# A change to a kernel

A Trainium2 kernel in raw Bass for eight cores. Each change is traced through the code before it is run; then its result is given, and at the end why.

## The inputs

From the reference program:

~~~python
kernel_name = 'mk_prb_d1_jaxref_2048_f175f1'
def setup_inputs(seed: int = 0):
    np.random.seed(seed)
    _w = jnp.asarray
    def _L0_attn_setup():
        import jax, jax.numpy as jnp
        import numpy as np
        D_MODEL = 2048
        D_INNER = 4096
        LN_EPS = 1e-05
        key = jax.random.key(seed)
        k1, k2, k3, k4 = jax.random.split(key, 4)
        B, S = (2, 4096)
        x = jax.random.normal(k1, (B, S, D_MODEL), dtype=jnp.float32)
        gamma = jnp.ones((D_MODEL,), dtype=jnp.float32)
        beta = jnp.zeros((D_MODEL,), dtype=jnp.float32)
        W_in = jax.random.normal(k2, (2 * D_INNER, D_MODEL), dtype=jnp.float32) * 0.02
        W_out = jax.random.normal(k3, (D_MODEL, D_INNER), dtype=jnp.float32) * 0.02
        dt_min, dt_max = (0.001, 0.1)
        dt = jax.random.uniform(k4, (D_INNER,), dtype=jnp.float32) * (dt_max - dt_min) + dt_min
        return {'x': x, 'gamma': gamma, 'beta': beta, 'W_in': W_in, 'W_out': W_out, 'dt': dt}
    _L0_attn_in = _L0_attn_setup()
    def _L0_ffn_setup():
        import jax, jax.numpy as jnp
        import numpy as np
        ZERO_POINT = 128.0
        def _dequant(wq, scale):
            return (wq.astype(jnp.float32) - ZERO_POINT) * scale[:, None]
        key = jax.random.key(seed)
        ks = jax.random.split(key, 7)
        H, I = (2048, 8192)
        B, S = (2, 2048)
        hidden_state = jax.random.normal(ks[0], (B, S, H), dtype=jnp.float32)
        gate_w = jax.random.randint(ks[1], (I, H), 0, 256, dtype=jnp.int32)
        up_w = jax.random.randint(ks[2], (I, H), 0, 256, dtype=jnp.int32)
        down_w = jax.random.randint(ks[3], (H, I), 0, 256, dtype=jnp.int32)
        gate_scale = jax.random.uniform(ks[4], (I,), dtype=jnp.float32) * 0.02
        up_scale = jax.random.uniform(ks[5], (I,), dtype=jnp.float32) * 0.02
        down_scale = jax.random.uniform(ks[6], (H,), dtype=jnp.float32) * 0.02
        return {'hidden_state': hidden_state, 'gate_w': gate_w, 'gate_scale': gate_scale, 'up_w': up_w, 'up_scale': up_scale, 'down_w': down_w, 'down_scale': down_scale}
    _L0_ffn_in = _L0_ffn_setup()
    _d = {
        "L0_attn_x": _L0_attn_in["x"],
        "L0_attn_gamma": _L0_attn_in["gamma"],
        "L0_attn_beta": _L0_attn_in["beta"],
        "L0_attn_W_in": _L0_attn_in["W_in"],
        "L0_attn_W_out": _L0_attn_in["W_out"],
        "L0_attn_dt": _L0_attn_in["dt"],
        "L0_ffn_gate_w": _L0_ffn_in["gate_w"],
        "L0_ffn_gate_scale": _L0_ffn_in["gate_scale"],
        "L0_ffn_up_w": _L0_ffn_in["up_w"],
        "L0_ffn_up_scale": _L0_ffn_in["up_scale"],
        "L0_ffn_down_w": _L0_ffn_in["down_w"],
        "L0_ffn_down_scale": _L0_ffn_in["down_scale"],
    }
    _x0 = _d["L0_attn_x"]
    _d["L0_attn_x"] = jax.random.normal(jax.random.fold_in(jax.random.key(seed), 1), (16, 2048, 2048), dtype=_x0.dtype)
    del _x0
    return _d
~~~

## The kernel

This version passes the check below. Parts that the changes do not touch are left out, as marked.

~~~python
import numpy as np
from contextlib import ExitStack
import concourse.bass as bass
import concourse.mybir as mybir
import concourse.bass_utils as _bu
from concourse.bass_utils import run_bass_kernel_spmd
_orig_run_command = _bu.run_command
def _run_command_ldwopt(argv, **kwargs):
    argv = [a.replace("--enable-ldw-opt=false", "--enable-ldw-opt=true")
            if isinstance(a, str) else a for a in argv]
    return _orig_run_command(argv, **kwargs)
if _bu.run_command is not _run_command_ldwopt:
# ... lines 13 to 18 left out
AX = mybir.AxisListType
D = 2048
DI = 4096
II = 8192
TPC = 4096
TILE = 1024
NT = TPC // TILE
EPS = 1e-5
H = 512
BANK = {5: 0, 3: 0, 6: 0, 2: 1, 4: 1, 7: 1, 1: 2}
FIRST = (2, 5, 1)
ORDER = (2, 5, 1, 4, 3, 7, 6)
# ... lines 31 to 82 left out
    kind, _, hc = UNITS[u]
    return kind in "bd" and (t > 1 or (t == 1 and hc < 4))
def stored(t, u):
    kind, _, hc = UNITS[u]
    return kind in "bd" and ((t == 0 and hc < 4) or (t == 1 and hc >= 4))
# ... lines 88 to 137 left out
N_GU = counts("gu")
N_G = counts("g")
def upto(table, G):
    t, gi = divmod(G, NG)
    return table[-1] * t + table[gi]
# ... lines 143 to 147 left out
def build():
    nc = bass.Bass("TRN2", target_bir_lowering=False)
    x_td = nc.dram_tensor("x_td", [TPC, D], F32, kind="ExternalInput")
    x_dt = nc.dram_tensor("x_dt", [D, TILE], F32, kind="ExternalInput")
    x_ln = nc.dram_tensor("x_ln", [NT - 1, 32, 128, 512], F32, kind="ExternalInput")
    w_a = nc.dram_tensor("w_a", [32, 128, 4096], F32, kind="ExternalInput")
    w_b = nc.dram_tensor("w_b", [16, 128, 4096], F32, kind="ExternalInput")
    w_c = nc.dram_tensor("w_c", [64, 128, 4096], I32, kind="ExternalInput")
    w_d = nc.dram_tensor("w_d", [32, 128, 4096], I32, kind="ExternalInput")
    gamma_pm = nc.dram_tensor("gamma_pm", [128, 16], F32, kind="ExternalInput")
    beta_pm = nc.dram_tensor("beta_pm", [128, 16], F32, kind="ExternalInput")
    sg_pm = nc.dram_tensor("sg_pm", [128, 64], F32, kind="ExternalInput")
    su_pm = nc.dram_tensor("su_pm", [128, 64], F32, kind="ExternalInput")
    sd_pm = nc.dram_tensor("sd_pm", [128, 16], F32, kind="ExternalInput")
    dt_pm = nc.dram_tensor("dt_pm", [128, 32], F32, kind="ExternalInput")
    out_dt = nc.dram_tensor("out_dt", [D, TPC], F32, kind="ExternalOutput")
    w_scr = nc.dram_tensor("w_scr", [len(BD_SLOT), 128, 1024], BF16)
# ... lines 165 to 171 stand in the diff
            return st.enter_context(nc.semaphore(name))
        def sems(name, n):
            return [sem(f"{name}{j}") for j in range(n)]
        def sb(name, shape, dt_):
            return st.enter_context(nc.sbuf_tensor(name, shape, dt_))
        p_m = sem("p_m")
        s_dtl = sem("s_dtl")
# ... lines 179 to 192 stand in the diff
        v_base0 = sem("v_base0")
        a_aff = sem("a_aff")
        a_stg = sem("a_stg")
        s_st = sem("s_st")
# ... lines 197 to 203 stand in the diff
        s_lo = sems("s_lo", 2)
        g_sub = sem("g_sub")
# ... lines 206 to 208 left out
        a_lo = sems("a_lo", 2)
        s_raw = sems("s_raw", R_RAW)
# ... lines 211 to 213 left out
        s_wst = sems("s_wst", R_W)
        s_wl = sems("s_wl", R_W)
        s_x = sems("s_x", 4)
        v_xs = sem("v_xs")
        s_base = sems("s_base", 8)
        s_ost = sems("s_ost", 8)
# ... lines 220 to 230 left out
        v_x3 = sem("v_x3")
        g_a = sem("g_a")
# ... lines 233 to 239 stand in the diff
        sgc = sb("sgc", [128, 64], F32)
        suc = sb("suc", [128, 64], F32)
        sdc = sb("sdc", [128, 16], F32)
        dtw = sb("dtw", [128, 32], F32)
        dts = sb("dts", [128, 4], F32)
        X = sb("X", [128, 7 * 4096], BF16)
        acc = sb("acc", [128, 16 * TILE], F32)
        hop = sb("hop", [128, 4 * 7 * H], BF16)
        W = sb("W", [128, R_W * 1024], BF16)
        raw = sb("raw", [128, R_RAW * 4096], BF16)
# ... lines 250 to 255 stand in the diff
        ln_n = LN[:, 1280:1792]
        ln_o = [LN[:, 1792:2048].bitcast(BF16), LN[:, 2048:2304].bitcast(BF16)]
        st_buf = LN[:, 768:1792]
        bst = LN[:, 1792:1984]
        mv = LN[:, 1984:2000]
        st3 = LN[:, 2000:2024]
        ve = LN[:, 2024:2032]
        nt_ = LN[:, 2032:2040]
        def xt_chunk(c):
            src = X[:, c * 4096:(c + 1) * 4096] if c < 7 else hop[:, 0:4096]
# ... lines 266 to 276 stand in the diff
        def half(buf, h):
            return buf.rearrange("p (k n) -> p k n", k=2)[:, :, h * H:(h + 1) * H]
        def both(row):
            return row.unsqueeze(1).broadcast_to([128, 2, H])
        XB = (2, 6, 7, 5)
        def xsum(m, c):
            return 4 * (1, 4, 3, 7, 6).index(m) + c + 1
        def xop(m, kt, n=1):
            return X[:, (m - 1) * 4096 + kt * H:(m - 1) * 4096 + (kt + n) * H]
        def hopm(q, m):
            o = (q * 7 + m - 1) * H
            return hop[:, o:o + H]
        def bank(G, m):
            b = BANK[m]
            return ps[G % 2][:, b * H:(b + 1) * H]
        def tmp(G, j):
            o = ((G % 2) * 2 + j) * H
            return T[:, o:o + H]
        def accq(hc, r, c):
            o = (hc + 8 * r) * TILE + c * H
            return acc[:, o:o + H]
        def blk4(j):
            return sgb[:, j * H:(j + 1) * H]
# ... lines 300 to 303 left out
            return raw[:, o:o + 1024]
        def pair_of(G):
# ... lines 306 to 311 stand in the diff
                    for i in range(3):
                        mm = e.matmul(srow(r, c // 4)[:, (c % 4) * 128:(c % 4 + 1) * 128],
# ... lines 314 to 324 stand in the diff
                    if by == "load":
                        e.wait_ge(s_wl[ring], count)
# ... lines 327 to 330 left out
                    if kind == "z" and n == 0:
                        if m in XB[::3] and t == 0:
                            e.wait_ge(a_aff, 32)
                        elif m in XB[::3]:
                            e.wait_ge(s_x[XB.index(m)], 16 * 2 * t)
                        else:
                            e.wait_ge(v_xs, 20 * 2 * t + xsum(m, 3))
                    elif kind == "p" and n == 0:
                        if m in XB[::3]:
# ... lines 340 to 349 stand in the diff
                        e.wait_ge(v_x3, G - 1)
                    elif m == 1 and G >= 2:
# ... lines 352 to 354 left out
                    elif m == 3 and kind in "zgpu":
                        e.wait_ge(v_u, upto(N_AC, G))
                    elif m == 3:
                        e.wait_ge(a_s5, upto(N_L, G))
                    elif m == 7 and kind in "zp":
                        e.wait_ge(a_y2, upto(N_ZP, G))
                    elif m == 7:
                        e.wait_ge(v_y2, upto(N_O, G))
                    elif m == 6 and kind in "zp":
                        e.wait_ge(a_x2, upto(N_ZP, G))
                    elif m == 6:
                        e.wait_ge(v_x2, upto(N_O, G))
                    w0 = ring * 1024 + half * H
                    for kt in range(nk):
                        mov = xop(m, kt) if kind in "zgpu" else hopm(kt, m)
                        mm = e.matmul(bank(G, m), W[:, w0 + kt * 128:w0 + (kt + 1) * 128], mov,
                                      start=(kt == 0 and m in FIRST), stop=(kt == nk - 1),
# ... lines 372 to 378 stand in the diff
            for kp in range(8):
                for k in (kp, kp + 8):
# ... lines 381 to 396 stand in the diff
                e.wait_ge(a_fill, A_UPTO[N])
                e.dma_start(w_scr[BD_SLOT[n]], wslot(N)).then_inc(s_wst[N % R_W], 16)
# ... lines 399 to 404 left out
            def load_x(t, which, last):
                for j in (0, 3, 2, 1):
                    m = XB[j]
                    e.wait_ge(p_m, mdone(last, m))
                    e.dma_start(X[:, (m - 1) * 4096:m * 4096], x_scr[t, which][j]).then_inc(s_x[j], 16)
            def store_out(t, hc):
                e.wait_ge(v_x3, NG * t + GI[("d", 7, hc)] + 1)
                for r in range(2):
                    k = hc + 8 * r
                    e.dma_start(out_dt[k * 128:(k + 1) * 128, t * TILE:(t + 1) * TILE],
                                acc[:, k * TILE:(k + 1) * TILE]).then_inc(s_ost[hc], 16)
            def load_base(t, hc):
                e.wait_ge(s_ost[hc], 32 * t)
                for r in range(2):
                    k = hc + 8 * r
                    e.dma_start(acc[:, k * TILE:(k + 1) * TILE], base_scr[t, k]).then_inc(s_base[hc], 16)
            def load_stat(t, i):
# ... lines 422 to 424 left out
                e.dma_start(st_buf, x_td[r0:r0 + 128, (i % 2) * 1024:(i % 2 + 1) * 1024]).then_inc(s_st, 16)
# ... lines 426 to 433 left out
            def store_ln(t, c, which):
                sbk, kp = divmod(c, 8)
# ... lines 436 to 439 left out
            def store_base(t, c):
                sbk, kp = divmod(c, 8)
                e.wait_ge(g_lb, 32 * t + c + 1)
                dst = base_scr[t + 1].rearrange("(k2 k) p (h s n) -> k p k2 h s n", k2=2, h=2, s=4)
                src = ln_x.rearrange("p (k h n) -> p k h n", k=2, h=2)
                for k2 in range(2):
                    e.dma_start(dst[kp, :, k2, :, sbk, :], src[:, k2]).then_inc(s_lb, 16)
            nxt_st = nxt_ld = 0
            for t in range(NT):
                more = t + 1 < NT
                for i, (gi, m) in enumerate(PROD):
# ... lines 451 to 460 left out
                    while nxt_st < NT * NSLOT and free_at(nxt_st) + 3 <= NM * t + i:
# ... lines 462 to 465 left out
                    if m == 2:
# ... lines 467 to 470 left out
                            load_base(t, 6)
                            load_base(t, 7)
# ... lines 473 to 482 stand in the diff
                        if kind == "u" and more:
                            store_base(t, n)
                            store_ln(t, n, 1)
                        if kind == "d" and n == 7:
                            if hc == 0 and more:
# ... lines 488 to 494 left out
                    elif m == 1:
                        if kind == "z" and n == 0 and t > 0:
                            store_out(t - 1, 6)
# ... lines 498 to 505 stand in the diff
            store_out(NT - 1, 6)
            store_out(NT - 1, 7)
            for h in range(8):
                e.wait_ge(s_ost[h], 32 * NT)
        def pool(e):
            def load_raw(f):
# ... lines 512 to 517 left out
                if kind in "zg":
                    src = w_a[2 * n + (kind == "g")]
                elif kind in "pu":
                    src = w_c[2 * n + (kind == "u")]
                elif kind == "b":
                    src = w_b[4 * n + hc // 2]
                else:
# ... lines 525 to 534 stand in the diff
            def ln_part1(t, c):
                LU = 32 * t + c
                e.wait_ge(s_lnx, 16 * (LU + 1 + LU // 8 + 1))
                mu, rs = ln_row[:, 0:256], ln_row[:, 256:512]
                n2 = ln_n.rearrange("p (k n) -> p k n", k=2)
                if LU:
                    e.wait_ge(a_lo[0], LU)
                e.tensor_tensor(n2, ln_x.rearrange("p (k n) -> p k n", k=2),
                                mu.unsqueeze(1).broadcast_to([128, 2, 256]), ALU.subtract).then_inc(g_sub, 1)
                e.wait_ge(g_sub, LU + 1)
                e.tensor_tensor(n2, n2, rs.unsqueeze(1).broadcast_to([128, 2, 256]), ALU.mult).then_inc(g_n1, 1)
                e.wait_ge(g_n1, LU + 1)
                e.tensor_tensor(ln_x, ln_x, ln_n, ALU.add).then_inc(g_lb, 1)
            def ln_part2(t, c):
                LU = 32 * t + c
                n2 = ln_n.rearrange("p (k n) -> p k n", k=2)
                e.wait_ge(a_lo[1], LU + 1)
                e.tensor_tensor(n2, n2, ln_row[:, 512:768].unsqueeze(1).broadcast_to([128, 2, 256]),
                                ALU.mult).then_inc(g_n2, 1)
            nxt = R_RAW
            for t in range(NT):
                more = t + 1 < NT
                for i, (gi, m) in enumerate(PROD):
                    kind, n, hc = SEQ[gi]
                    G = NG * t + gi
                    while nxt < len(FORMED):
                        tp, up = FORMED[nxt - R_RAW]
                        if free_at(tp * NSLOT + U_LAST[up]) + 2 > NM * t + i:
# ... lines 563 to 570 stand in the diff
                        e.wait_ge(a_s5, upto(N_L, G))
                        e.tensor_tensor(tmp(G, 0), tmp(G, 0), tmp(G, 1), ALU.add).then_inc(g_u, 1)
                    elif m == 1 and kind in "bd":
# ... lines 574 to 578 left out
                        else:
                            e.wait_ge(a_v, 2 * upto(N_D, G))
                            v0, v1 = tmp(G, 0), tmp(G, 1)
                        a11, a22 = accq(hc, 0, 0), accq(hc, 1, 1)
                        e.tensor_tensor(a11, a11, v0, ALU.add).then_inc(g_a, 1)
# ... lines 584 to 593 stand in the diff
                e.wait_ge(v_var, n + 1)
                t3 = st3[:, 8:16] if n % 2 == 0 else st3[:, 16:24]
# ... lines 596 to 614 stand in the diff
                        k = kp + 8 * k2
# ... lines 616 to 623 stand in the diff
                if LU:
                    e.wait_ge(s_lo[1], 16 * LU)
                e.activation(ln_o[1], ln_n, AF.Copy).then_inc(a_lo[1], 1)
            def ln_affine(t, c):
# ... lines 628 to 631 left out
                for k2 in range(2):
                    k = c % 8 + 8 * k2
                    ins = e.activation(ln_o[0][:, k2 * 256:(k2 + 1) * 256], ln_n[:, k2 * 256:(k2 + 1) * 256],
                                       AF.Identity, bias=bet[:, k:k + 1], scale=gam[:, k:k + 1])
                ins.then_inc(a_lo[0], 1)
            nf = 0
            nc_ = 0
            def a_fills(upto_m):
                nonlocal nf
                while nf < NT * NSLOT and free_at(nf) <= upto_m:
# ... lines 642 to 648 left out
            def piece(N, t, u, h, gi, m):
# ... lines 650 to 656 left out
                src = rawb(f, 0 if m == 3 else 3)
                dst = wslot(N)
                if kind in "bd":
                    o = (SEQ[gi][2] - hc) * H
                    src, dst = src[:, o:o + H], dst[:, h * H:(h + 1) * H]
                if kind in "zgb":
                    e.activation(dst, src, AF.Copy).then_inc(a_fill, 1)
                else:
                    e.wait_ge(a_conv, 2 * INT_UPTO[f])
                    e.activation(dst, src, AF.Copy, bias=-128.0 if m == 3 else 128.0).then_inc(a_fill, 1)
            def conv(upto_m):
                nonlocal nc_
                while nc_ < len(FORMED):
# ... lines 670 to 672 left out
                    if UNITS[u][0] in "pud":
                        e.wait_ge(s_raw[nc_ % R_RAW], 16 * (nc_ // R_RAW + 1))
                        for b in (3, 1):
                            e.activation(rawb(nc_, b), rawb(nc_, b), AF.Copy, bias=-256.0).then_inc(a_conv, 1)
                    nc_ += 1
            for t in range(NT):
                for i, (gi, m) in enumerate(PROD):
                    kind, n, hc = SEQ[gi]
                    G = NG * t + gi
                    P = pair_of(G) if kind in "zgpu" else 0
                    s0 = 1.0 if kind == "z" else sgc[:, n:n + 1]
                    s1 = 1.0 if kind == "z" else sgc[:, n + 32:n + 33]
# ... lines 685 to 691 stand in the diff
                            e.wait_ge(a_sg, 2 * upto(N_ZP, G - 2))
                        e.wait_ge(p_m, mdone(G, 2))
                        e.activation(tmp(G, 0), bank(G, 2), AF.Copy).then_inc(a_s2, 1)
                    elif m == 5 and kind in "bd":
                        e.wait_ge(p_m, mdone(G, 5))
                        e.activation(tmp(G, 1), bank(G, 5), AF.Copy).then_inc(a_s5, 1)
                    elif m == 1 and kind == "d":
                        e.wait_ge(v_v, G + 1)
                        e.activation(tmp(G, 0), tmp(G, 1), AF.Copy, scale=sd0).then_inc(a_v, 1)
                        e.wait_ge(a_v, 2 * upto(N_D, G) - 1)
# ... lines 702 to 709 stand in the diff
                        e.wait_ge(p_m, mdone(G, 3))
                        e.activation(blk4(0), bank(G, 3), AF.Silu, scale=s0).then_inc(a_x2, 1)
                    elif m == 7 and kind in "zp":
                        e.wait_ge(v_y3, G + 1)
                        e.activation(blk4(3), tmp(G, 1), AF.Silu, scale=s0).then_inc(a_sg, 1)
                    elif m == 6 and kind in "zp":
                        e.wait_ge(v_x3, G + 1)
                        e.activation(blk4(2), tmp(G, 0), AF.Silu, scale=s1).then_inc(a_sg, 1)
                    elif kind == "g" and m in (4, 3, 7, 6):
                        if m == 4:
                            e.wait_ge(v_y2, upto(N_O, G))
# ... lines 721 to 727 stand in the diff
                        else:
# ... lines 729 to 737 stand in the diff
        def dve(e):
            def newton(rsb, veb):
                e.reciprocal(rsb, rsb)
                e.drain()
                e.tensor_mul(nt_[:, :], rsb, rsb)
                e.drain()
                e.tensor_mul(nt_[:, :], nt_[:, :], veb)
                e.drain()
                e.tensor_scalar(nt_[:, :], nt_[:, :], -0.5, 1.5, ALU.mult, ALU.add)
                e.drain()
                e.tensor_mul(rsb, rsb, nt_[:, :])
                e.drain()
            mean = mv[:, :].rearrange("p (c s) -> p c s", s=2)[:, :, 0]
            var = mv[:, :].rearrange("p (c s) -> p c s", s=2)[:, :, 1]
            mu_, rs_, r2_ = st3[:, 0:8], st3[:, 8:16], st3[:, 16:24]
            def stats1(n):
# ... lines 754 to 756 left out
                e.drain()
                e.tensor_scalar(ve[:, :], var, EPS, None, ALU.add).then_inc(v_var, 1)
            def stats2(n):
# ... lines 760 to 762 left out
                e.drain()
                e.tensor_mul(ve[:, :], ve[:, :], var)
                e.drain()
                e.tensor_scalar(ve[:, :], ve[:, :], EPS, None, ALU.add).then_inc(v_var, 1)
# ... lines 767 to 799 stand in the diff
                while nfill < NT * NSLOT and free_at(nfill) <= upto_m:
                    t, n = divmod(nfill, NSLOT)
# ... lines 802 to 807 left out
            def piece(N, t, u, h, gi, m):
# ... lines 809 to 824 left out
                if m == 1:
                    e.tensor_tensor(dst, b11, b22, ALU.add).then_inc(v_fill, 1)
                elif m == 2:
                    e.tensor_tensor(dst, b21, b22, ALU.add).then_inc(v_fill, 1)
                elif m == 5:
                    e.tensor_tensor(dst, b11, b12, ALU.add).then_inc(v_fill, 1)
                elif m == 6:
                    e.tensor_tensor(dst, b21, b11, ALU.subtract).then_inc(v_fill, 1)
# ... lines 833 to 835 left out
            for kp in range(8):
                xb = xnt[kp % 2]
# ... lines 838 to 845 left out
                for h in range(2):
                    e.wait_ge(v_sub, 2 * kp + h + 1)
                    e.tensor_tensor(half(xb, h), half(xb, h), both(srow(1, h)), ALU.mult).then_inc(v_xn, 1)
                if kp:
                    e.wait_ge(a_aff, 4 * kp)
                for h in range(2):
                    e.wait_ge(v_xn, 2 * kp + h + 1)
                    e.tensor_tensor(half(x2t, h), half(xb, h), both(srow(2, h)), ALU.mult).then_inc(v_xr, 1)
                for k2 in range(2):
                    a = xk[:, k2, :]
                    e.tensor_tensor(a, a, xb[:, k2 * TILE:(k2 + 1) * TILE], ALU.add).then_inc(v_base0, 1)
            def x_sum(s, j):
                m, c = (1, 4, 3, 7, 6)[j // 4], j % 4
                def x(op):
                    return xop(op, 2 * c, 2)
                if s == 0:
                    e.wait_ge(a_aff, 32)
                elif m == 1:
                    e.wait_ge(s_x[0], 16 * s)
                    e.wait_ge(s_x[3], 16 * s)
                elif m == 4:
                    e.wait_ge(s_x[2], 16 * s)
                else:
                    e.wait_ge(s_x[1], 16 * s)
                if m == 1:
                    e.tensor_tensor(x(1), x(2), x(5), ALU.add).then_inc(v_xs, 1)
                elif m == 4:
                    e.tensor_tensor(x(4), x(7), x(2), ALU.subtract).then_inc(v_xs, 1)
                elif m == 3:
                    e.tensor_tensor(x(3), x(6), x(5), ALU.subtract).then_inc(v_xs, 1)
                elif m == 7:
                    e.wait_ge(v_xs, 20 * s + xsum(4, c))
                    e.tensor_tensor(x(7), x(7), x(5), ALU.add).then_inc(v_xs, 1)
                else:
                    e.wait_ge(v_xs, 20 * s + xsum(3, c))
                    e.tensor_tensor(x(6), x(2), x(6), ALU.add).then_inc(v_xs, 1)
# ... lines 882 to 893 stand in the diff
                return e.scalar_tensor_tensor(a, p, sdc[:, col:col + 1], a, ALU.mult, ALU.add)
            e.wait_ge(v_base0, 16)
            e.drain()
            for t in range(NT):
                more = t + 1 < NT
                for i, (gi, m) in enumerate(PROD):
# ... lines 900 to 902 left out
                    A, B = tmp(G, 0), tmp(G, 1)
                    if kind in "bd":
                        a11, a12, a21, a22 = (accq(hc, r, c) for r in range(2) for c in range(2))
                        L = upto(N_L, G)
                        if kind == "b" and n == 0 and t > 0 and m == 2:
                            e.wait_ge(s_base[hc], 32 * t)
                        if m == 1:
                            e.wait_ge(g_u, L)
                            e.wait_ge(p_m, mdone(G, 1))
                            e.tensor_tensor(B, bank(G, 1), A, ALU.subtract).then_inc(v_v, 1)
# ... lines 913 to 922 left out
                        elif m == 6:
# ... lines 924 to 926 left out
                            if kind == "b" and n == 3 and more:
                                if hc == 0:
                                    stats1(t + 1)
                                elif hc == 2:
# ... lines 931 to 951 stand in the diff
                    if m == 5:
                        e.wait_ge(a_s2, G + 1)
                        e.wait_ge(p_m, mdone(G, 5))
                        e.tensor_tensor(A, bank(G, 5), A, ALU.add).then_inc(v_u, 1)
                    elif m == 1:
                        e.wait_ge(v_u, upto(N_AC, G))
                        e.wait_ge(p_m, mdone(G, 1))
                        e.tensor_tensor(A, bank(G, 1), A, ALU.subtract).then_inc(v_v, 1)
                    elif m == 4:
                        if kind == "g":
                            e.wait_ge(p_m, mdone(G, 4))
                            e.tensor_scalar(h21, bank(G, 4), 15.0, -15.0, ALU.min, ALU.max).then_inc(v_y2, 1)
                        elif kind == "u":
                            e.wait_ge(a_y2, P + 1)
                            e.wait_ge(p_m, mdone(G, 4))
                            e.scalar_tensor_tensor(h21, bank(G, 4), w1, z21, ALU.mult, ALU.mult).then_inc(v_y2, 1)
                    elif m == 3:
                        if kind == "g":
                            e.wait_ge(p_m, mdone(G, 3))
                            e.tensor_scalar(h12, bank(G, 3), 15.0, -15.0, ALU.min, ALU.max).then_inc(v_x2, 1)
                        elif kind == "u":
                            e.wait_ge(a_x2, P + 1)
                            e.wait_ge(p_m, mdone(G, 3))
                            e.scalar_tensor_tensor(h12, bank(G, 3), w0, z12, ALU.mult, ALU.mult).then_inc(v_x2, 1)
                    elif m == 7:
                        e.wait_ge(v_v, G + 1)
                        e.wait_ge(p_m, mdone(G, 7))
                        e.tensor_tensor(B, bank(G, 7), A, ALU.add).then_inc(v_y3, 1)
                        if kind == "g":
                            e.wait_ge(v_y3, G + 1)
# ... lines 982 to 1018 stand in the diff
                        for j in range(2):
                            o = (c * 4 + 2 * hf + j) * 6
# ... lines 1021 to 1047 left out
        hc, ne = a.shape[:2]
# ... lines 1049 to 1075 left out
def kernel(**inputs):
# ... lines 1077 to 1080 left out
    parts = []
# ... lines 1082 to 1084 left out
    return np.concatenate(parts, axis=0)
~~~

## The check

Each version is built for the chip and then run in the instruction-level simulator with its race detector on. The run must end, and the outputs must be finite and agree with the reference within bounds. A version can fail by a data race, a semaphore race, a deadlock, NaN or inf, wrong values, a read of memory that it has not written, or a refusal by the build. The simulator fills memory that was never written with NaN and refuses most reads of bytes that still belong to an earlier tile.

## Change 1, to the kernel above

~~~diff
--- before.py
+++ after.py
@@ -165,7 +165,6 @@
     x_scr = nc.dram_tensor("x_scr", [NT, 2, 4, 128, 4096], BF16)
     base_scr = nc.dram_tensor("base_scr", [NT, 16, 128, TILE], F32)
     rows_scr = nc.dram_tensor("rows_scr", [NT, 4, 3, 2, 128], F32)
-    dt_scr = nc.dram_tensor("dt_scr", [2, 128], F32)
     st = ExitStack()
     with st:
         def sem(name):
@@ -179,14 +178,14 @@
         s_cst = sem("s_cst")
         s_xt = sems("s_xt", 8)
         s_xd = sems("s_xd", 8)
-        s_dt1 = sem("s_dt1")
-        s_dt2 = sem("s_dt2")
-        s_stg = sems("s_stg", 2)
+        s_stg = sems("s_stg", 4)
         v_dt = sem("v_dt")
         a_dt = sem("a_dt")
         g_id = sem("g_id")
         v_sp = sem("v_sp")
+        p_dt = sem("p_dt")
         p_rows = sem("p_rows")
+        a_rows = sem("a_rows")
         v_sub = sem("v_sub")
         v_xn = sem("v_xn")
         v_xr = sem("v_xr")
@@ -197,7 +196,6 @@
         v_bst = sem("v_bst")
         v_var = sem("v_var")
         a_sqrt = sem("a_sqrt")
-        v_rows = sem("v_rows")
         s_rows = sem("s_rows")
         s_lnx = sem("s_lnx")
         s_lb = sem("s_lb")
@@ -233,7 +231,6 @@
         a_sg = sem("a_sg")
         v_clip = sem("v_clip")
         a_sc = sem("a_sc")
-        v_hb = sem("v_hb")
         v_h = sem("v_h")
         gam = sb("gam", [128, 16], F32)
         bet = sb("bet", [128, 16], F32)
@@ -250,6 +247,7 @@
         T = sb("T", [128, 4 * H], F32)
         sgb = sb("sgb", [128, 4 * H], BF16)
         LN = sb("LN", [128, 2304], F32)
+        psx = st.enter_context(nc.psum_tensor("psx", [128, H], F32))
         ps = [st.enter_context(nc.psum_tensor(f"ps{s}", [128, 3 * H], F32)) for s in range(2)]
         ln_row = LN[:, 0:768]
         ln_x = LN[:, 768:1280]
@@ -266,11 +264,14 @@
             return src.bitcast(F32)
         xnt = [hop[:, 0:4096].bitcast(F32), hop[:, 4096:8192].bitcast(F32)]
         x2t = hop[:, 8192:12288].bitcast(F32)
-        stage = [T[:, 0:1024].bitcast(BF16), T[:, 1024:2048].bitcast(BF16)]
+        stage = [T[:, 0:1024].bitcast(BF16), T[:, 1024:2048].bitcast(BF16),
+                 hop[:, 12288:14336], LN[:, 0:1024].bitcast(BF16)]
         ident = sgb[:, 512:640]
         ones = sgb[:, 640:768]
         sp3 = [sgb[:, 768 + 32 * i:768 + 32 * i + 24] for i in range(3)]
         rem = sgb[:, 864:912].bitcast(F32)
+        dsp = [sgb[:, 912 + 2 * i:914 + 2 * i] for i in range(3)]
+        row_t = LN[0:24, 2048:2176]
         def srow(r, h):
             j = 2 * r + h
             return ps[j // 3][:, (j % 3) * H:(j % 3 + 1) * H]
@@ -306,6 +307,12 @@
             return upto(N_GU, G) - (kind_of(G) in "gu")
         def pe(e):
             e.wait_ge(g_id, 2)
+            for j in range(2):
+                e.wait_ge(v_dt, 2 * j + 1)
+                for i in range(3):
+                    mm = e.matmul(psx[:, 0:128], dsp[i][:, j:j + 1].broadcast_to([128, 128]), ident,
+                                  start=(i == 0), stop=(i == 2), skip_group_check=True)
+                mm.then_inc(p_dt, 1)
             e.wait_ge(v_sp, 1)
             for r in range(3):
                 for c in range(8):
@@ -314,11 +321,20 @@
                                       sp3[i][:, r * 8 + c:r * 8 + c + 1].broadcast_to([128, 128]), ident,
                                       start=(i == 0), stop=(i == 2), skip_group_check=True)
             mm.then_inc(p_rows, 1)
+            def turn_rows(t):
+                e.wait_ge(g_id, 2 * t + 4)
+                e.wait_ge(v_sp, t + 2)
+                for i in range(3):
+                    mm = e.matmul(psx[0:24, 0:128], sp3[i], ident, start=(i == 0), stop=(i == 2),
+                                  skip_group_check=True)
+                mm.then_inc(p_rows, 1)
             for t in range(NT):
                 for gi, m in PROD:
                     kind, n, hc = SEQ[gi]
                     G = NG * t + gi
                     nk = 8 if kind in "zgpu" else 4
+                    if kind == "b" and n == 3 and hc == 6 and m == 2 and t + 1 < NT:
+                        turn_rows(t)
                     sl, half = SLOT_OF[(gi, m)]
                     by, count = PIECE[(t, gi, m)]
                     ring = (t * NSLOT + sl) % R_W
@@ -340,10 +356,10 @@
                             e.wait_ge(s_x[XB.index(m)], 16 * (2 * t + 1))
                         else:
                             e.wait_ge(v_xs, 20 * (2 * t + 1) + xsum(m, 3))
-                    elif kind == "b" and hc == 0 and m == 2:
-                        e.wait_ge(v_h, 48 * t + 4 * n + 4)
-                    elif kind == "d" and hc == 0 and m == 2:
-                        e.wait_ge(v_h, 48 * t + 16 + 4 * n + 4)
+                    elif kind == "b" and hc == 0:
+                        e.wait_ge(v_h, 7 * (48 * t + 4 * n + 3) + ORDER.index(m) + 1)
+                    elif kind == "d" and hc == 0:
+                        e.wait_ge(v_h, 7 * (48 * t + 16 + 4 * n + 3) + ORDER.index(m) + 1)
                     if m == 2 and G >= 2:
                         e.wait_ge(v_y3, G - 1)
                     elif m == 5 and G >= 2:
@@ -372,7 +388,7 @@
                                       skip_group_check=True)
                     mm.then_inc(p_m, 1)
         def sp(e):
-            for c in range(8):
+            for c in range(0, 8, 2):
                 e.dma_start(xt_chunk(c), x_td[c * 128:(c + 1) * 128, :]).then_inc(s_xt[c], 16)
             for src, dst in ((gamma_pm, gam), (beta_pm, bet), (sg_pm, sgc), (su_pm, suc), (sd_pm, sdc)):
                 e.dma_start(dst[:, :], src[:, :]).then_inc(s_cst, 16)
@@ -381,16 +397,14 @@
                     e.dma_start(acc[:, k * TILE:(k + 1) * TILE],
                                 x_dt[k * 128:(k + 1) * 128, :]).then_inc(s_xd[kp], 16)
             def store_rows(t):
-                e.wait_ge(v_rows, t)
+                e.wait_ge(a_rows, t)
                 for r in range(3):
-                    for h in range(2):
-                        o = r * 8 + h * 4
-                        e.dma_start(rows_scr[t][:, r, h].rearrange("s p -> p s"), st3[:, o:o + 4],
-                                    allow_slow_non_contiguous=True).then_inc(s_rows, 16)
+                    e.dma_start(rows_scr[t][:, r].rearrange("s h n -> h s n"),
+                                row_t[r * 8:(r + 1) * 8, :]).then_inc(s_rows, 16)
             for kp in range(8):
                 e.wait_ge(a_stg, 2 * (kp + 1))
                 e.dma_start(x_scr[0, 1][:, :, kp * H:(kp + 1) * H].rearrange("j p n -> p j n"),
-                            stage[kp % 2].rearrange("p (j n) -> p j n", j=4)).then_inc(s_stg[kp % 2], 16)
+                            stage[kp % 4].rearrange("p (j n) -> p j n", j=4)).then_inc(s_stg[kp % 4], 16)
             def store_slot(N):
                 t, n = divmod(N, NSLOT)
                 e.wait_ge(v_fill, V_UPTO[N])
@@ -473,10 +487,10 @@
                         if kind == "b" and n == 3:
                             if hc == 0:
                                 if t == 0:
-                                    e.wait_ge(s_stg[0], 64)
-                                    e.wait_ge(s_stg[1], 64)
+                                    for j in range(4):
+                                        e.wait_ge(s_stg[j], 32)
                                 load_x(t, 1, NG * t + GI[("g", 15, 0)])
-                            if hc == 6 and more:
+                            if hc == 7 and more:
                                 store_rows(t + 1)
                         if kind == "p" and n and more:
                             store_ln(t, n - 1, 0)
@@ -498,8 +512,8 @@
                             store_out(t - 1, 7)
                         if kind == "z" and more:
                             load_stat(t, n)
-                        if kind == "b" and n == 3 and hc == 7 and more:
-                            e.wait_ge(s_rows, 96 * (t + 1))
+                        if kind == "p" and n == 0 and more:
+                            e.wait_ge(s_rows, 48 * (t + 1))
                             load_ln(t, 0)
                         if kind == "u" and n < 31 and more:
                             load_ln(t, n + 1)
@@ -525,10 +539,12 @@
                     src = w_d[4 * n + hc // 2]
                 r = f % R_RAW
                 e.dma_start(raw[:, r * 4096:(r + 1) * 4096], src).then_inc(s_raw[r], 16)
-            e.memset(ones, 1.0).then_inc(g_id, 1)
-            e.wait_ge(g_id, 1)
-            e.affine_select(ident, ones, [[-1, 128]], ALU.is_equal, 0.0, base=0,
-                            channel_multiplier=1).then_inc(g_id, 1)
+            def identity(n):
+                e.memset(ones, 1.0).then_inc(g_id, 1)
+                e.wait_ge(g_id, 2 * n + 1)
+                e.affine_select(ident, ones, [[-1, 128]], ALU.is_equal, 0.0, base=0,
+                                channel_multiplier=1).then_inc(g_id, 1)
+            identity(0)
             e.wait_ge(s_xt[7], 16)
             for f in range(R_RAW):
                 load_raw(f)
@@ -563,8 +579,14 @@
                             break
                         load_raw(nxt)
                         nxt += 1
-                    if m == 2 and kind == "p" and more:
+                    if m == 3 and kind == "b" and n == 3 and hc == 3 and more:
+                        e.wait_ge(v_h, 7 * (48 * t + 16))
+                        identity(t + 1)
+                    elif m == 2 and kind == "p" and more and n:
                         ln_part1(t, n)
+                    elif m == 2 and kind == "u" and more and n == 0:
+                        ln_part1(t, 0)
+                        ln_part2(t, 0)
                     elif m == 2 and kind == "u" and more:
                         ln_part2(t, n)
                     elif m == 5 and kind in "bd":
@@ -584,10 +606,8 @@
                         e.tensor_tensor(a22, a22, v1, ALU.add).then_inc(g_a, 1)
         def act(e):
             e.dma_start(dtw[:, :], dt_pm[:, :]).then_inc(s_dtl, 16)
-            e.wait_ge(v_dt, 1)
-            e.dma_start(dt_scr[0].unsqueeze(1), dts[:, 0:1]).then_inc(s_dt1, 16)
-            e.wait_ge(s_dt1, 16)
-            e.dma_start(sgb[:, 0:256].bitcast(F32), dt_scr[0].partition_broadcast(128)).then_inc(s_dt1, 16)
+            for c in range(1, 8, 2):
+                e.dma_start(xt_chunk(c), x_td[c * 128:(c + 1) * 128, :]).then_inc(s_xt[c], 16)
             e.wait_ge(v_dt, 2)
             e.activation(dtw[:, :], dtw[:, :], AF.Exp, bias=dts[:, 2:3], scale=-1.0).then_inc(a_dt, 1)
             def root(n):
@@ -596,19 +616,9 @@
                 e.activation(t3, ve[:, :], AF.Sqrt).then_inc(a_sqrt, 1)
             root(0)
             root(1)
-            e.wait_ge(v_dt, 3)
-            e.dma_start(dt_scr[1].unsqueeze(1), dts[:, 1:2]).then_inc(s_dt2, 16)
-            e.wait_ge(s_dt2, 16)
-            e.dma_start(sgb[:, 256:512].bitcast(F32), dt_scr[1].partition_broadcast(128)).then_inc(s_dt2, 16)
             e.wait_ge(s_cst, 80)
             for kp in range(8):
                 xb = xnt[kp % 2]
-                e.wait_ge(v_xn, 2 * kp + 2)
-                if kp >= 2:
-                    e.wait_ge(s_stg[kp % 2], 16 * (kp // 2))
-                for k2 in range(2):
-                    o = k2 * TILE
-                    e.activation(stage[kp % 2][:, o:o + TILE], xb[:, o:o + TILE], AF.Copy).then_inc(a_stg, 1)
                 for h in range(2):
                     e.wait_ge(v_xr, 2 * kp + h + 1)
                     for k2 in range(2):
@@ -616,8 +626,14 @@
                         o = k2 * TILE + h * H
                         e.activation(xop(XB[2 * k2 + h], kp), x2t[:, o:o + H], AF.Identity,
                                      bias=bet[:, k:k + 1], scale=gam[:, k:k + 1]).then_inc(a_aff, 1)
-            e.wait_ge(s_stg[0], 64)
-            e.wait_ge(s_stg[1], 64)
+                e.wait_ge(v_xn, 2 * kp + 2)
+                if kp >= 4:
+                    e.wait_ge(s_stg[kp % 4], 16 * (kp // 4))
+                for k2 in range(2):
+                    o = k2 * TILE
+                    e.activation(stage[kp % 4][:, o:o + TILE], xb[:, o:o + TILE], AF.Copy).then_inc(a_stg, 1)
+            for j in range(4):
+                e.wait_ge(s_stg[j], 32)
             def ln_cast(t, c):
                 LU = 32 * t + c
                 e.wait_ge(g_n1, LU + 1)
@@ -685,7 +701,7 @@
                     sd0, sd1 = sdc[:, hc:hc + 1], sdc[:, hc + 8:hc + 9]
                     if m == 2:
                         if G >= 2 and kind_of(G - 2) in "gu":
-                            e.wait_ge(v_h, upto(N_GU, G - 2))
+                            e.wait_ge(v_h, 7 * upto(N_GU, G - 2))
                         elif G >= 2 and kind_of(G - 2) in "bd":
                             e.wait_ge(g_a, 2 * upto(N_L, G - 2))
                         elif G >= 2:
@@ -702,8 +718,11 @@
                         e.activation(tmp(G, 1), tmp(G, 1), AF.Copy, scale=sd1).then_inc(a_v, 1)
                     elif m == 1 and kind == "b" and n == 3 and t + 1 < NT and hc in (0, 2):
                         root(2 * (t + 1) + hc // 2)
+                    elif m == 1 and kind == "b" and n == 3 and t + 1 < NT and hc == 6:
+                        e.wait_ge(p_rows, t + 2)
+                        e.activation(row_t, psx[0:24, 0:128], AF.Copy).then_inc(a_rows, 1)
                     elif m == 4 and kind in "zp":
-                        e.wait_ge(v_h, P)
+                        e.wait_ge(v_h, 7 * P)
                         e.wait_ge(p_m, mdone(G, 4))
                         e.activation(blk4(1), bank(G, 4), AF.Silu, scale=s1).then_inc(a_y2, 1)
                     elif m == 3 and kind in "zp":
@@ -721,7 +740,7 @@
                             buf = hopm(n % 4, 7)
                         elif m == 3:
                             e.wait_ge(v_x2, upto(N_O, G))
-                            buf = hopm(n % 4, 3)
+                            buf = hopm(n % 4, 6)
                         elif m == 7:
                             e.wait_ge(v_clip, 2 * upto(N_G, G) - 1)
                             buf = tmp(G, 1)
@@ -729,9 +748,11 @@
                             e.wait_ge(v_clip, 2 * upto(N_G, G))
                             buf = tmp(G, 0)
                         e.activation(buf, buf, AF.Silu).then_inc(a_sc, 1)
-                    if kind == "p" and m == 3 and t + 1 < NT:
+                    if kind == "p" and m == 3 and n and t + 1 < NT:
                         ln_cast(t, n)
                     elif kind == "u" and m == 3 and t + 1 < NT:
+                        if n == 0:
+                            ln_cast(t, 0)
                         ln_affine(t, n)
                     conv(NM * t + i)
                     a_fills(NM * t + i)
@@ -767,33 +788,41 @@
             def stats3(n):
                 e.wait_ge(a_sqrt, 2 * n + 2)
                 newton(r2_, ve[:, :])
-                ins = e.tensor_copy(mu_, mean)
-                if n:
-                    ins.then_inc(v_rows, 1)
+                e.tensor_copy(mu_, mean)
+            def split(parts, left, src):
+                e.drain()
+                e.tensor_copy(parts[0], src)
+                e.drain()
+                e.tensor_tensor(left, src, parts[0], ALU.subtract)
+                e.drain()
+                e.tensor_copy(parts[1], left)
+                e.drain()
+                e.tensor_tensor(left, left, parts[1], ALU.subtract)
+                e.drain()
+                return e.tensor_copy(parts[2], left)
             e.wait_ge(s_dtl, 16)
-            e.tensor_reduce(dts[:, 0:1], dtw[:, :], AX.X, ALU.min).then_inc(v_dt, 1)
+            e.tensor_reduce(dts[:, 0:1], dtw[:, :], AX.X, ALU.min)
+            split([d[:, 0:1] for d in dsp], rem[:, 0:1], dts[:, 0:1]).then_inc(v_dt, 1)
+            e.wait_ge(p_dt, 1)
+            e.tensor_reduce(dts[:, 2:3], psx[:, 0:128], AX.X, ALU.min).then_inc(v_dt, 1)
+            e.wait_ge(a_dt, 1)
+            e.tensor_reduce(dts[:, 1:2], dtw[:, :], AX.X, ALU.add)
+            split([d[:, 1:2] for d in dsp], rem[:, 0:1], dts[:, 1:2]).then_inc(v_dt, 1)
+            e.wait_ge(p_dt, 2)
+            e.tensor_reduce(dts[:, 3:4], psx[:, 0:128], AX.X, ALU.add)
+            e.drain()
+            e.reciprocal(dts[:, 3:4], dts[:, 3:4])
+            e.drain()
+            e.tensor_scalar(dtw[:, :], dtw[:, :], dts[:, 3:4], None, ALU.mult)
             for c in range(8):
                 e.wait_ge(s_xt[c], 16)
                 for j in range(4):
                     o = (c * 4 + j) * 6
                     e.bn_stats(bst[:, o:o + 6], xt_chunk(c)[:, j * 512:(j + 1) * 512]).then_inc(v_bst, 1)
-            e.wait_ge(s_dt1, 32)
-            e.tensor_reduce(dts[:, 2:3], sgb[:, 0:256].bitcast(F32), AX.X, ALU.min).then_inc(v_dt, 1)
             stats1(0)
-            e.wait_ge(a_dt, 1)
-            e.tensor_reduce(dts[:, 1:2], dtw[:, :], AX.X, ALU.add).then_inc(v_dt, 1)
             stats2(0)
             stats3(0)
-            e.drain()
-            e.tensor_copy(sp3[0], st3)
-            e.drain()
-            e.tensor_tensor(rem, st3, sp3[0], ALU.subtract)
-            e.drain()
-            e.tensor_copy(sp3[1], rem)
-            e.drain()
-            e.tensor_tensor(rem, rem, sp3[1], ALU.subtract)
-            e.drain()
-            e.tensor_copy(sp3[2], rem).then_inc(v_sp, 1)
+            split(sp3, rem, st3).then_inc(v_sp, 1)
             nfill = 0
             def fills(upto_m):
                 nonlocal nfill
@@ -882,12 +911,6 @@
             fills(0)
             for j in range(20):
                 x_sum(0, j)
-            e.wait_ge(s_dt2, 32)
-            e.tensor_reduce(dts[:, 3:4], sgb[:, 256:512].bitcast(F32), AX.X, ALU.add)
-            e.drain()
-            e.reciprocal(dts[:, 3:4], dts[:, 3:4])
-            e.drain()
-            e.tensor_scalar(dtw[:, :], dtw[:, :], dts[:, 3:4], None, ALU.mult)
             def take(kind, col, a, p):
                 if kind == "b":
                     return e.tensor_tensor(a, p, a, ALU.add)
@@ -931,21 +954,20 @@
                                     stats2(t + 1)
                                 elif hc == 4:
                                     stats3(t + 1)
-                        if hc >= 2 and m in (1, 3, 6) and (kind == "b" and n == 3 or
-                                                           kind == "d" and n == 7 and more):
-                            s = 2 * t + (1 if kind == "b" else 2)
-                            j = 3 * (hc - 2) + (1, 3, 6).index(m)
-                            x_sum(s, j)
-                            if j == 17:
-                                x_sum(s, 18)
-                                x_sum(s, 19)
+                                    split(sp3, rem, st3).then_inc(v_sp, 1)
+                        if hc >= 2 and m in (1, 3) and (kind == "b" and n == 3 or
+                                                        kind == "d" and n == 7 and more):
+                            x_sum(2 * t + (1 if kind == "b" else 2), 2 * (hc - 2) + (m == 3))
                         continue
                     P = pair_of(G)
                     q = n % 4
                     c0 = 4 * (upto(N_G, G) - 1)
-                    hb0 = 5 * P - 2 * (P - (upto(N_G, G) - (kind == "g")))
+                    h0 = 7 * P
                     z12, z21, z22, z11 = (blk4(j) for j in range(4))
-                    h11, h22, h12, h21 = hopm(q, 2), hopm(q, 5), hopm(q, 3), hopm(q, 7)
+                    h11, h22, h12, h21 = hopm(q, 2), hopm(q, 5), hopm(q, 6), hopm(q, 7)
+                    if kind in "pz" and n == 0 and t + (kind == "p") > 0 and m in (2, 5, 1, 4):
+                        for j in range(2):
+                            x_sum(2 * t + (kind == "p"), 12 + 2 * (2, 5, 1, 4).index(m) + j)
                     if kind in "gu":
                         w0 = dtw[:, n:n + 1] if kind == "g" else suc[:, n:n + 1]
                         w1 = dtw[:, n + 16:n + 17] if kind == "g" else suc[:, n + 32:n + 33]
@@ -982,37 +1004,38 @@
                             e.tensor_scalar(B, B, 15.0, -15.0, ALU.min, ALU.max).then_inc(v_clip, 1)
                             e.wait_ge(a_sc, c0 + 2)
                             e.wait_ge(a_y2, P + 1)
-                            e.scalar_tensor_tensor(h21, h21, w1, z21, ALU.mult, ALU.mult).then_inc(v_hb, 1)
+                            e.scalar_tensor_tensor(h21, h21, w1, z21, ALU.mult, ALU.mult)
                             e.wait_ge(a_x2, P + 1)
-                            e.scalar_tensor_tensor(h12, h12, w0, z12, ALU.mult, ALU.mult).then_inc(v_hb, 1)
+                            e.scalar_tensor_tensor(h12, h12, w0, z12, ALU.mult, ALU.mult)
+                            e.wait_ge(a_sc, c0 + 3)
+                            e.wait_ge(a_sg, 2 * P + 1)
+                            e.scalar_tensor_tensor(h11, B, w0, z11, ALU.mult, ALU.mult).then_inc(v_h, 1)
                         elif kind == "u":
                             e.wait_ge(v_y3, G + 1)
                             e.wait_ge(a_sg, 2 * P + 1)
-                            e.scalar_tensor_tensor(h11, B, w0, z11, ALU.mult, ALU.mult).then_inc(v_hb, 1)
+                            e.scalar_tensor_tensor(h11, B, w0, z11, ALU.mult, ALU.mult).then_inc(v_h, 1)
                     elif m == 6:
                         e.wait_ge(p_m, mdone(G, 6))
                         e.tensor_tensor(A, bank(G, 6), A, ALU.add).then_inc(v_x3, 1)
                         if kind == "g":
                             e.wait_ge(v_x3, G + 1)
                             e.tensor_scalar(A, A, 15.0, -15.0, ALU.min, ALU.max).then_inc(v_clip, 1)
-                            e.wait_ge(a_sc, c0 + 3)
-                            e.wait_ge(a_sg, 2 * P + 1)
-                            e.scalar_tensor_tensor(h11, B, w0, z11, ALU.mult, ALU.mult).then_inc(v_hb, 1)
                             e.wait_ge(a_sc, c0 + 4)
                             e.wait_ge(a_sg, 2 * P + 2)
-                            e.scalar_tensor_tensor(h22, A, w1, z22, ALU.mult, ALU.mult).then_inc(v_hb, 1)
+                            e.scalar_tensor_tensor(h22, A, w1, z22, ALU.mult, ALU.mult).then_inc(v_h, 1)
                         elif kind == "u":
                             e.wait_ge(v_x3, G + 1)
                             e.wait_ge(a_sg, 2 * P + 2)
-                            e.scalar_tensor_tensor(h22, A, w1, z22, ALU.mult, ALU.mult).then_inc(v_hb, 1)
+                            e.scalar_tensor_tensor(h22, A, w1, z22, ALU.mult, ALU.mult).then_inc(v_h, 1)
                         if kind in "gu":
-                            e.wait_ge(v_hb, hb0 + (4 if kind == "g" else 2))
-                            e.tensor_tensor(hopm(q, 6), h11, h12, ALU.add)
-                            e.tensor_tensor(hopm(q, 4), h21, h11, ALU.subtract).then_inc(v_hb, 1)
-                            e.tensor_tensor(hopm(q, 1), h11, h22, ALU.add)
-                            e.wait_ge(v_hb, hb0 + (5 if kind == "g" else 3))
-                            e.tensor_tensor(h12, h12, h22, ALU.subtract)
+                            e.wait_ge(v_h, h0 + 2)
+                            e.tensor_tensor(hopm(q, 1), h11, h22, ALU.add).then_inc(v_h, 1)
+                            e.tensor_tensor(hopm(q, 4), h21, h11, ALU.subtract).then_inc(v_h, 1)
+                            e.tensor_tensor(hopm(q, 3), h12, h22, ALU.subtract).then_inc(v_h, 1)
+                            e.wait_ge(v_h, h0 + 4)
                             e.tensor_tensor(h21, h21, h22, ALU.add).then_inc(v_h, 1)
+                            e.wait_ge(v_h, h0 + 5)
+                            e.tensor_tensor(h12, h11, h12, ALU.add).then_inc(v_h, 1)
                     if kind == "g" and m == 4 and more:
                         c, hf = divmod(n, 2)
                         e.wait_ge(s_st, 16 * (16 * t + n + 1))
~~~

### Trace

1. The diff in order.
- `dt_scr` goes. `s_stg` grows from 2 to 4. `p_dt` and `a_rows` arrive; `v_rows`, `v_hb`, `s_dt1` and `s_dt2` leave.
- New PSUM tensor `psx`, [128, 512] F32. `stage` has four buffers, two of them in `hop[:, 12288:14336]` and `LN[:, 0:1024]`. `dsp` lies in `sgb`, `row_t` in `LN[0:24, 2048:2176]`.
- PE: dt broadcast, `turn_rows`, and `v_h` waits per product.
- SP: even `xt` chunks only, rows stored from `row_t`, `s_stg` waits, `load_ln(t, 0)` moved.
- Pool: `identity(n)`; LN part 1 of chunk 0 moved to `u`.
- ACT: odd chunks, affine before staging, row copy, Silu of h12 in `hopm(.,6)`.
- DVE: `split`, dt first, `x_sum` spread differently, seven `v_h` increments per pair.

2. dt path. `v_dt` reaches 1 (split), 2 (min), 3 (split). PE waits for `2 * j + 1`, that is 1 and 3, and ACT waits for 2. `dsp[i][:, j:j+1]` broadcast against `ident` gives dsp[n] on every row. The second group overwrites `psx` only after `v_dt` 3, which follows the min read. `dsp` spans sgb 912 to 918, `rem` 864 to 912, and `sp3` ends at 856. Every chained DVE read has a `drain()`. Closed.

3. PSUM. `psx` is 2 KiB, one bank; `ps` is twice three banks. Seven of eight banks are used. Closed.

4. h values. For g, `v_h` goes h11 = 1, h22 = 2, hop1 = 3, hop4 = 4, hop3 = 5, hop7 = 6, hop6 = 7. PE at `hc == 0` waits for `7 * (48 * t + 4 * n + 3) + ORDER.index(m) + 1`. For t = 0, n = 0 that is 22 for m = 2 (h11 of pair 3) up to 28 for m = 6. Buffers match: h11 is hop 2, h22 hop 5, h21 hop 7, h12 hop 6. h21 is overwritten after `h0 + 4`, past its read by hop4. h12 is overwritten after `h0 + 5`, past its read by hop3. In g, h21 and h12 no longer increment, but both precede h22 on DVE's FIFO, and `h0 + 2` needs h22 complete. ACT's Silu target also became `hopm(n % 4, 6)`. Last u pair, t = 3, n = 31: P = 191, final value 1344, and PE's last wait is 7 * 191 + 7 = 1344. Closed.

5. g at m = 7. DVE waits `a_sc` c0 + 3. ACT gives it after `v_clip` 2N - 1, which DVE has just raised. No cycle.

6. x sums. In b n = 3, hc 2 to 7 with m 1 and 3 gives j = 0 to 11. In p n = 0, m 2, 5, 1, 4 gives j = 12 to 19. PE's m = 7 waits for 16 sums and m = 6 for 20. For `z`, s = 2t with t > 0. Since j = 12 to 19 precede DVE's work on m = 7, neither wait starves. Closed.

7. Identity and rows. `g_id` is 2, then 4 for t = 0; PE waits for `2 * t + 4` = 4 and `v_sp` 2. Pool waits `v_h` 7 * 16 = 112, all g pairs, so blk4(1) is dead. ACT's next write to blk4(1), in p n = 0, waits for a PE product behind `turn_rows`. `a_rows` rises once a tile; three DMAs of 16 make 48. Row r*8 + h*4 + s goes to [s, r, h], as before.
The DMA pairs a [2, 4, 128] DRAM pattern with an [8, 128] SBUF operand. Element counts agree (1024). Whether the builder demands equal ranks is unknown and carries no verdict.

8. `row_t` overlaps `ln_o[1]`. Within a tile, ACT's `ln_cast(t, 0)` follows Pool, which follows `s_lnx`, issued behind `s_rows` 48(t+1). Across tiles, the wait for the last `s_lo[1]` stands in lines left out.

9. LN chunk 0. Pool at u n = 0 m = 2 blocks in `ln_part2` on `a_lo[1]` until ACT reaches m = 3. ACT casts before `ln_affine`, which needs that part 2. SP's `store_base(t, 0)` waits `g_lb` 32t + 1, from part 1. No cycle in the printed lines. Conversions in between depend on raw loads whose lead is left out.

10. Staging. ACT waits `s_stg[kp % 4]` >= 16 for kp = 4 to 7; totals are 32 each. `hop[:, 12288:14336]` is clear of `x2t`, which ends at 12288, and of chunk 7. Does later use of hop race with the store from stage 2? ACT waits `s_stg[j]` 32 before its main loop and DVE's h writes follow ACT semaphores. That closes for hop and for T.

11. Stage 3 is `LN[:, 0:1024]`. Who writes those bytes next? `st_buf = LN[:, 768:1792]` shares columns 768 to 1023 on all 128 partitions. Its writer is not ACT or DVE but a DMA from SP: `load_stat(t, n)` at kind z, m = 1, `more`. For t = 0, n = 0 SP runs: `e.wait_ge(a_stg, 16)`, store of kp = 7 from `stage[3]` with `s_stg[3]` going to 32, then the main loop, then `load_stat(0, 0)` three products in. SP's only printed wait for `s_stg` is `for j in range(4): e.wait_ge(s_stg[j], 32)` at b n = 3 hc = 0, long after. ACT's wait orders ACT, not SP.

12. Can another SP wait bring that order? `store_out` needs t > 0. Slot stores apply to b and d units. `a_stg` proves that ACT wrote the stage, not that the DMA finished reading it. `load_stat`'s first lines are left out; the natural hazards there are earlier `bn_stats` reads or LN traffic of an earlier tile, none of which implies `s_stg[3]`. The old stages lay in T, away from `st_buf`, so no old line needed this order. The Trainium skill's DMA page says that two DMAs are ordered only by waiting on the first one's completion semaphore, and that nothing orders transfers across the 16 engines. The kp = 7 store reads while `load_stat(0, 0)` may write. That is a write after read with no printed order. The kp = 3 store is safe: ACT waited for its 16 before rewriting stage 3, and SP saw `a_stg` 16.

13. Weighing. Counts, banks and h buffers close. The fault found is DMA against DMA on LN columns 768 to 1023 at the first z unit, met before any row or LN change runs. Doubts remain over the omitted lines of SP's loop and over the row DMA's shapes. The forecast is a data race between the last staging store and the first statistics load.

Verdict before the run: it fails with a data race (chance of passing: 33 in 100).

### Result

The version passed the check. It also gave the right result on a Trainium2 chip.

## Why change 1 passed

A near version failed with a data race:

~~~text
RaceCondition: Single-core race (core 0)
WRITE(sgb) without proper synchronization with prior op READ(sgb) that updates s_rows to 16, but this WRITE only waited on s_rows >= 0. The prior op is SDMA packets on HWDGE queue of SP (qSPDynamicHW) engines 0,1 (#109 on engine 0).
Prior Instruction I-81704 :  SP DMACopy out=[dt.float32@rows_scr_set+3072:[[128, 2], [768, 4], [1, 128]]] in=[dt.float32@sgb_set+512:[[1024, 8], [1, 1], [1, 128]]] queue=qSPDynamicHW mode=Copy oob_is_err=True cce_op=AluOpType.bypass single_packet=False ant_dge_precooked=False  update:S[s_rows]+=16
[cut]
~~~

From that version to this one:

~~~diff
--- before.py
+++ after.py
@@ -272,5 +272,5 @@
         rem = sgb[:, 864:912].bitcast(F32)
         dsp = [sgb[:, 912 + 2 * i:914 + 2 * i] for i in range(3)]
-        row_t = sgb[0:24, 1024:1280].bitcast(F32)
+        row_t = LN[0:24, 2048:2176]
         def srow(r, h):
             j = 2 * r + h
~~~

The new row buffer could most easily break, because SP's DMAs read it after ACT has moved on. `row_t = LN[0:24, 2048:2176]` shares bytes with `ln_o[1]`. The next printed writer there is `ln_cast(t, 0)`, behind `g_n1`; Pool raises that only after `s_lnx`, and SP issues `load_ln(t, 0)` only after `e.wait_ge(s_rows, 48 * (t + 1))`. Three DMAs of 16 make 48, so all row stores have landed.

In the near version `row_t` was `sgb[0:24, 1024:1280]`, inside `blk4(2)`. The message names the read in I-81704: offset 512 in fp32 is bf16 column 1024, and destination offset 3072 is `rows_scr[1]`, r = 0. The write to `sgb` had waited only for `s_rows >= 0`. Likely it is ACT's `e.activation(blk4(2), tmp(G, 0), AF.Silu, scale=s1)` at p, n = 0, m = 6; the message prints no writer. No printed ACT line waits on `s_rows`, and SP's wait holds back only what SP issues after it and what depends on that.

The deciding rule is from the message and the Trainium skill's DMA page: bytes a DMA reads may be rewritten only behind its completion semaphore or an equivalent order. `st3`, `ve` and `nt_` end at column 2040, below `row_t`.

The trace in hindsight. Steps 11 and 12 went wrong. They asked for an `s_stg[3]` wait between the kp = 7 store and `load_stat(0, 0)`, and cited the rule that nothing orders the 16 engines. Both DMAs are issued by `sp`, and both have 128 partitions as the slowest dimension on the SBUF side and 128 rows on the DRAM side, so by the DMA page each partition falls to the same engine and queue. That page says that when a later descriptor completes, an earlier one has finished reading, though not writing. The hazard is a write after a read, so that statement likely covers it; no run isolates this pair. Step 12 used the half of the rule meant for reads of an earlier write, and treated an order it had not seen as absent. Step 13 and the verdict carried that false fault on as the forecast.

Step 8 stated the within-tile chain correctly, but did not rank it as the riskiest access. Step 7's doubt about ranks is answered for the near version: its message shows the DMA built with `[1024, 8]` against `[128, 2], [768, 4]`. Its other counts hold: 48, 112, 16 and 20.

To carry over. When a DMA's source buffer moves to bytes that other engines reuse, follow the completion semaphore to the next writer of each byte; where that writer is a DMA on the same queue, check the partition split and whether the hazard is write after read before calling it a race.
